# A change to a kernel

A Trainium2 kernel in raw Bass. Each change is traced through the code before it is run; then its result is given, and at the end why.

## The inputs

From the reference program:

~~~python
kernel_name = 'mk_adj_preln_d4_adj_r2_98d958'
~~~

The reference program's inputs, by name, type and shape:

~~~text
x: float32 [5120, 64]
adj: float32 [5120, 5120]
L0_gnn_W_u: float32 [64, 64]
L0_gnn_diag_u: float32 [2048]
L0_gnn_par_u: float32 [2]
L0_gnn_W_i: float32 [64, 64]
L0_gnn_diag_i: float32 [3072]
L0_gnn_par_i: float32 [2]
L0_gnn_ln_gamma: float32 [64]
L0_gnn_ln_beta: float32 [64]
L2_gnn_weights: float32 [4, 64, 64]
L2_gnn_bias: float32 [64]
L3_gnn_W: float32 [64, 64]
L3_gnn_b: float32 [64]
~~~

## The kernel

This version passes the check below. Parts that the changes do not touch are left out, as marked.

~~~python
import concourse.bass as bass
from concourse import mybir
from contextlib import ExitStack
import numpy as np
F32 = mybir.dt.float32
ALU = mybir.AluOpType
ACT = mybir.ActivationFunctionType
AX = mybir.AxisListType
P = 128
N = 5120
D = 64
U = 2048
B = 512
# ... lines 14 to 24 stand in the diff
EPS = 1e-5
RD = SUB * D
class Chain:
    def __init__(self, eng, sem):
        self.eng, self.sem, self.n = eng, sem, 0
# ... lines 30 to 33 left out
WEIGH = [5, None, None, 4, None]
# ... lines 35 to 37 left out
class Plan:
    def __init__(self):
        self.tiles = []
        self.step_tile = []
        self.rows = []
# ... lines 43 to 49 left out
        turns = set()
        covered = {(0, m): set() for m in range(NB)}
        for p in range(PASSES):
# ... lines 53 to 63 left out
            for m, k in seq:
                while ready[p, k] > len(self.step_tile) or \
                        left[m] == 1 and WEIGH[p] and len(self.step_tile) + WEIGH[p] in turns:
                    self.step_tile.append(None)
                step, n = len(self.step_tile), len(self.tiles)
                diagonal = k == m and left[m] == 1 and m != order[-1]
                fed = step + READY[p] if diagonal and p + 1 < PASSES else ready.get((p + 1, k), 1 << 30)
                dual = p + 1 < PASSES and fed <= step + LAG
                self.step_tile.append(n)
                self.tiles.append((p, m, k, dual))
                self.first_own.setdefault((p, m), n)
                self.last_own[p, m] = n
                if dual:
                    covered[p + 1, m].add(k)
                    self.duals_in.setdefault(max(step, fed), []).append(n)
                left[m] -= 1
                if left[m] == 0:
                    if WEIGH[p]:
                        turns.add(step + WEIGH[p])
                    self.row_no[p, m] = len(self.rows)
                    self.end_step[p, m] = step
                    self.ended.setdefault(step, []).append(len(self.rows))
                    self.rows.append((p, m))
# ... lines 87 to 90 left out
        turns = sorted((self.end_step[p, m] + WEIGH[p], self.row_no[p, m]) for (p, m) in self.rows if WEIGH[p])
        self.weigh_no = {r: q for q, (_, r) in enumerate(turns)}
        self.own_no, self.dual_no, count = {}, {}, 0
        last_dual_step = {}
        for s, n in enumerate(self.step_tile):
            if n is not None:
                count += 1
                self.own_no[n] = count
            for n in self.duals_in.get(s, []):
                count += 1
                self.dual_no[n] = count
                p, m, k, _ = self.tiles[n]
# ... lines 103 to 107 left out
        events = sorted((self.end_step[p, m] + d, -d, self.row_no[p, m], j)
                        for (p, m) in self.rows for j, d in enumerate(MAKE[p]))
        self.made_no = {(r, j): i + 1 for i, (_, _, r, j) in enumerate(events)}
        self.part_saved_in = {}
        for i, row in enumerate(self.dual_rows):
# ... lines 113 to 115 left out
    def bank(self, r):
        i = r - NB * (PASSES - 1)
        return r % OWN_BANKS if i < 0 else [1, 2, 0, 3, 4][i % (OWN_BANKS + DUAL_BANKS)]
    def used_no(self, n):
        return self.dual_no.get(n, self.own_no[n])
    def rows_at(self, step, delay, *passes):
        return [r for r in self.ended.get(step - delay, []) if self.rows[r][0] in passes]
    def turns_at(self, step, delay=0):
        return [r for r, (p, m) in enumerate(self.rows) if WEIGH[p] and self.end_step[p, m] + WEIGH[p] == step - delay]
def gnn_stack(nc, x_d, adj_d, wu_d, du_d, pu_d, wi_d, di_d, pi_d, gam_d, bet_d, w2_d, b2_d, w3_d, b3_d, out_d):
    plan = Plan()
    ctx = ExitStack()
    with ctx:
        def sb(name, shape, dt=F32, stack=ctx):
# ... lines 130 to 142 stand in the diff
        total = sb("total", [P, NT])
        rstd = sb("rstd", [P, NT])
        minus_half = sb("minus_half", [P, NT])
        gam = sb("gam", [P, D])
        bet = sb("bet", [P, D])
        b2 = sb("b2", [P, D])
        b3 = sb("b3", [P, D])
        w_in = sb("w_in", [D, 2, D])
        w0 = sb("w0", [D, D])
        fold_weigh = sb("fold_weigh", [P, 3, 2 * D])
        w3 = sb("w3", [D, D])
# ... lines 154 to 178 stand in the diff
        stored = [sem(f"stored{s}") for s in range(STAGED)]
# ... lines 180 to 189 stand in the diff
        t_done = sem("t_done")
        t_copied = sem("t_copied")
        t_turned = sem("t_turned")
        t_ready = sem("t_ready")
# ... lines 194 to 199 left out
        ego_copied = sem("ego_copied")
# ... lines 201 to 208 left out
        rows_ready = sem("rows_ready")
# ... lines 210 to 214 left out
        deg_ready = sem("deg_ready")
        dis_ready = sem("dis_ready")
        out_ready = sem("out_ready")
# ... lines 218 to 227 stand in the diff
        LN_START = [("start", m) for m in range(NB)]
        LN_H = [x for i in range(NB + 3) for x in ((("h", i),) if i < NB else ()) + ((("x", i - 3),) if i >= 3 else ())]
        LN_PASS = [(p, m) for p, m in plan.rows if p in (0, 3)]
        LN_NO = {x: i for i, x in enumerate(LN_START + LN_H + LN_PASS)}
        CENTRED_NO = {x: i for i, x in enumerate([x for x in LN_START + LN_H + LN_PASS if x[0] != "h"])}
# ... lines 233 to 247 stand in the diff
            return v[:, :].unsqueeze(1).broadcast_to(row_shape)
# ... lines 249 to 320 stand in the diff
                    if m >= 1:
                        pe.wait_ge(ego_copied, m)
                    for a in range(SUB):
                        last = nc.tensor.transpose(ego_turning[:, a * P:(a + 1) * P], S[:, m * SUB + a, :], ident[:, :])
                    last.then_inc(ego_turned, 1)
# ... lines 326 to 332 stand in the diff
                    for a in range(SUB):
                        last = nc.tensor.matmul(ego_product[:, a, :], ego_t[r % 2][0:D, a * P:(a + 1) * P],
                                                w_in[:, 0 if r * B < U else 1, :], start=True, stop=True)
                    last.then_inc(ego_mult, 1)
# ... lines 337 to 354 stand in the diff
                if i < NB:
                    pe.wait_ge(h_added, TOTAL_TILES - NB + i + 1)
                    if i >= 2:
                        pe.wait_ge(squared, LN_NO["h", i - 2] + 1)
                    for a in range(SUB):
                        last = nc.tensor.matmul(aux[i % 2][:, a * D:(a + 1) * D], h_acc[:, i, a * P:(a + 1) * P],
                                                fold_centred[:, :], start=True, stop=True)
                    last.then_inc(h_rows, 1)
                if i == NB:
                    pe.wait_ge(squared, LN_NO["h", NB - 1] + 1)
# ... lines 365 to 394 stand in the diff
                else:
                    pe.wait_ge(rows_ready, features_made(plan.row_no[p - 1, k], len(MAKE[p - 1]) - 1))
            for s in range(N_STEPS):
                if NB - 1 + s < END_STAGES:
                    end_of_layer(NB - 1 + s)
                n = plan.step_tile[s]
                if n is not None:
                    p, m, k, dual = plan.tiles[n]
                    pe.wait_ge(whole_in[slot(n)], 16 * (n // SLOTS + 1))
                    features_wait(p, k)
                    first, last_one = plan.first_own[p, m] == n, plan.last_own[p, m] == n
                    number = NB * p + (m if p % 2 == 0 else NB - 1 - m)
                    if first:
                        before = [r for r in range(number) if plan.bank(r) == plan.bank(number)]
                        if before:
                            pe.wait_ge(y_saved, before[-1] + 1)
                        elif plan.bank(number) >= OWN_BANKS:
                            pe.wait_ge(part_saved, len(plan.dual_rows))
                    multiply(FEATURES[p][:, of(k)], whole[slot(n)], own_bank[plan.bank(number)], first, last_one) \
                        .then_inc(multiplied, 1)
                for r in plan.rows_at(s, 1, *range(PASSES)):
                    pe.wait_ge(y_saved, r + 1)
                    p = plan.rows[r][0]
# ... lines 418 to 421 left out
                    for a in range(SUB):
                        turned_y = y_sb[r % 2][:, a * P:(a + 1) * P]
                        if p in (1, 2, 3):
                            last = nc.tensor.matmul(y_wide[:, a, :], turned_y, fold_weigh[:, p - 1, :], start=True, stop=True)
                        else:
                            last = nc.tensor.transpose(y_wide[:, a, :], turned_y, ident[:, :])
                    last.then_inc(y_rows, 1)
                for r in plan.turns_at(s):
                    q, (p, m) = plan.weigh_no[r], plan.rows[r]
                    pe.wait_ge(rows_ready, features_made(r, 0))
                    if q >= 1:
                        pe.wait_ge(feat_copied, q)
                    for a in range(SUB):
                        last = nc.tensor.transpose(aux[1][0:D, a * P:(a + 1) * P], SOURCE[p][:, m * SUB + a, :], ident[:, :])
                    last.then_inc(feat_turned, 1)
                for r in plan.turns_at(s, 1):
                    q, (p, m) = plan.weigh_no[r], plan.rows[r]
# ... lines 439 to 443 left out
                    for a in range(SUB):
                        last = nc.tensor.matmul(weighed[:, a, :], feat_t[q % 2][:, a * P:(a + 1) * P], WEIGHTS[p][:, :],
                                                start=True, stop=True)
                    last.then_inc(feat_mult, 1)
                for n in plan.duals_in.get(s, []):
                    p, m, k, _ = plan.tiles[n]
# ... lines 450 to 452 left out
                    first, last_one = plan.first_dual[row] == n, plan.last_dual[row] == n
                    if first and i >= 2:
                        pe.wait_ge(part_saved, i - 1)
                    multiply(FEATURES[p + 1][:, of(k)], whole[slot(n)], dual_bank[i % 2], first, last_one) \
                        .then_inc(multiplied, 1)
        @block.scalar
        def _(act):
            def square(row, v, out):
                if row[0] == "h":
                    act.wait_ge(h_rows, row[1] + 1)
                else:
                    act.wait_ge(centred, CENTRED_NO[row] + 1)
                nc.scalar.activation(out, v, ACT.Square).then_inc(squared, 1)
            def copy_ego(m):
# ... lines 467 to 502 stand in the diff
                    nc.scalar.activation(E[:, of(i), :], aux_rows[i % 2], ACT.Copy)
                    if i >= 2:
                        act.wait_ge(var_ready, LN_NO["h", i - 2] + 1)
                    square(("h", i), aux_rows[i % 2], sq[i % 2][:, :, :])
                if 0 <= i - 3 < NB:
# ... lines 508 to 529 stand in the diff
                for i in plan.part_saved_in.get(s, []):
                    p, m = plan.dual_rows[i]
                    act.wait_ge(multiplied, plan.dual_no[plan.last_dual[p, m]])
# ... lines 533 to 539 stand in the diff
                    if q >= 2:
                        act.wait_ge(feat_mult, q - 1)
                    nc.scalar.activation(feat_t[q % 2][:, :], aux[1][0:D, :], ACT.Copy).then_inc(feat_copied, 1)
                for r in plan.rows_at(s, 4, 4):
                    p, m = plan.rows[r]
# ... lines 545 to 550 left out
        def _(dve):
            chain = Chain(dve, dve_step)
            stt = nc.vector.scalar_tensor_tensor
            def centre(row, v, m, out):
                chain.step(nc.vector.tensor_reduce(total[:, of(m)], v, AX.X, ALU.add))
                stt(out, over_features(total[:, of(m)]), -1.0 / D, v, ALU.mult, ALU.add).then_inc(centred, 1)
            def variance(row, squares, m):
                dve.wait_ge(squared, LN_NO[row] + 1)
                chain.step(nc.vector.tensor_reduce(rstd[:, of(m)], squares, AX.X, ALU.add))
                nc.vector.tensor_scalar(rstd[:, of(m)], rstd[:, of(m)], 1.0 / D, EPS, ALU.mult, ALU.add).then_inc(var_ready, 1)
            def relu_norm(row, c, m, out):
                dve.wait_ge(pow_ready, LN_NO[row] + 1)
                return stt(out, c, 0.0, over_features(rstd[:, of(m)]), ALU.max, ALU.mult)
            def sum_rows(g, m):
# ... lines 565 to 573 stand in the diff
                    variance(("start", i - 1), sq[(i - 1) % 2][:, :, :], i - 1)
                if 0 <= i - 2 < NB:
# ... lines 576 to 584 stand in the diff
                    m = i - 4
# ... lines 586 to 593 stand in the diff
                    ins = nc.vector.tensor_copy(h_acc[:, m, :], acc[m % 2][:, :])
                else:
                    ins = nc.vector.tensor_tensor(h_acc[:, m, :], acc[m % 2][:, :], h_acc[:, m, :], ALU.add)
                ins.then_inc(h_added, 1)
            def end_of_layer(i):
                if 0 <= i - 1 < NB:
                    variance(("h", i - 1), sq[(i - 1) % 2][:, :, :], i - 1)
                if 0 <= i - 2 < NB:
                    m = i - 2
# ... lines 603 to 609 stand in the diff
            def group(g, followed=True):
                for m in range(NB):
# ... lines 612 to 628 stand in the diff
                if NB - 1 + s < END_STAGES:
                    end_of_layer(NB - 1 + s)
                for r in plan.rows_at(s, MAKE[3][1], 3):
                    p, m = plan.rows[r]
                    dve.wait_ge(feat_mult, plan.weigh_no[r] + 1)
                    g = F[:, of(m), :]
                    nc.vector.tensor_tensor(g, weighed, over_nodes(b3), ALU.add).then_inc(mult_read, 1)
                    dve.wait_ge(mult_read, plan.weigh_no[r] + 1)
                    dve.wait_ge(dis_ready, 1)
# ... lines 638 to 644 stand in the diff
                    p, m = plan.rows[r]
                    if p == 0:
                        dve.wait_ge(feat_mult, plan.weigh_no[r] + 1)
                        nc.vector.tensor_tensor(X[:, of(m), :], weighed, X[:, of(m), :], ALU.add).then_inc(mult_read, 1)
# ... lines 649 to 655 stand in the diff
                for r in plan.rows_at(s, 2, *range(PASSES)):
                    p, m = plan.rows[r]
                    dve.wait_ge(y_rows, r + 1)
                    if p == 0:
                        x = X[:, of(m), :]
# ... lines 661 to 667 stand in the diff
                    elif p == 2:
                        v = E[:, of(m), :]
                        stt(v, y_part, 2.0, v, ALU.mult, ALU.subtract).then_inc(rows_ready, 1)
                        nc.vector.tensor_tensor(X[:, of(m), :], y_weighed, X[:, of(m), :], ALU.add).then_inc(y_read, 1)
# ... lines 672 to 681 stand in the diff
                        chain.step(stt(o, o, 0.0, over_features(dis[:, of(m)]), ALU.max, ALU.mult))
                        if i >= 2:
                            dve.wait_ge(out_stored[i % 2], 16 * (i // 2))
                        nc.vector.tensor_tensor(out_rows[i % 2][:, :, :], o, X[:, of(m), :], ALU.add).then_inc(out_ready, 1)
                for r in plan.rows_at(s, 1, *range(PASSES)):
                    p, m = plan.rows[r]
# ... lines 688 to 690 left out
                    if (p, m) in DUAL_NO:
                        dve.wait_ge(part_saved, DUAL_NO[p, m] + 1)
                        ins = nc.vector.tensor_tensor(y_sb[r % 2][:, :], own_bank[plan.bank(r)], part[:, m, :], ALU.add)
                    else:
                        ins = nc.vector.tensor_copy(y_sb[r % 2][:, :], own_bank[plan.bank(r)])
                    ins.then_inc(y_saved, 1)
        @block.gpsimd
        def _(pool):
# ... lines 699 to 701 left out
            chain.step(op.memset(ident[:, :], 0.0))
            chain.step(op.memset(fold[:, :], 0.0))
            op.affine_select(out=ident[:, :], in_=ident[:, :], compare_op=ALU.not_equal, fill=1.0, base=0,
                             pattern=[[-1, P]], channel_multiplier=1).then_inc(made, 1)
            op.affine_select(out=fold[:, :], in_=fold[:, :], compare_op=ALU.not_equal, fill=1.0, base=0,
                             pattern=[[-1, D]], channel_multiplier=1).then_inc(made, 1)
            pool.wait_ge(made, 2)
            op.affine_select(out=fold[:, :], in_=fold[:, :], compare_op=ALU.not_equal, fill=1.0, base=-D,
                             pattern=[[-1, D]], channel_multiplier=1).then_inc(made, 1)
            pool.wait_ge(made, 3)
            op.tensor_scalar(fold_centred[:, :], fold[:, :], -1.0 / D, None, ALU.add).then_inc(made, 1)
            def raise_variances(rows):
                for row in rows:
                    pool.wait_ge(var_ready, LN_NO[row] + 1)
                    v = rstd[:, of(row[1])]
                    op.tensor_tensor(v, v, minus_half[:, 0:SUB], ALU.pow).then_inc(pow_ready, 1)
# ... lines 718 to 720 left out
            chain.step(op.tensor_tensor(X[:, :, :], X[:, :, :], R[:, :, :], ALU.add))
            chain.step(op.tensor_tensor(X[:, :, :], X[:, :, :], bet[:, :].unsqueeze(1).broadcast_to([P, NT, D]), ALU.add))
            chain.step(op.tensor_copy(fold_weigh[:, :, 0:D], fold[:, :].unsqueeze(1).broadcast_to([P, 3, D])))
# ... lines 724 to 728 left out
            for row in LN_H:
                raise_variances([row])
                if row[0] == "h":
                    m = row[1]
                    e, x = E[:, of(m), :], X[:, of(m), :]
                    pool.wait_ge(pow_ready, LN_NO[row] + 1)
                    chain.step(op.tensor_tensor(e, e, over_features(rstd[:, of(m)]), ALU.mult))
                    chain.step(op.tensor_tensor(e, e, over_nodes(gam), ALU.mult))
                    op.tensor_tensor(x, x, e, ALU.add).then_inc(x_ready, 1)
            pool.wait_ge(deg_ready, 1)
            chain.step(op.tensor_scalar(dis[:, :], dis[:, :], 1.0, None, ALU.add))
            chain.step(op.tensor_scalar(diag[:, :], dis[:, :], 0.0, None, ALU.is_equal))
            chain.step(op.tensor_tensor(dis[:, :], dis[:, :], diag[:, :], ALU.add))
            chain.step(op.tensor_tensor(dis[:, :], dis[:, :], minus_half[:, :], ALU.pow))
            chain.step(op.tensor_scalar(diag[:, :], diag[:, :], -1.0, 1.0, ALU.mult, ALU.add))
            op.tensor_tensor(dis[:, :], dis[:, :], diag[:, :], ALU.mult).then_inc(dis_ready, 1)
# ... lines 745 to 762 left out
~~~

## The check

Each version is built for the chip and then run in the instruction-level simulator with its race detector on. The run must end, and the outputs must be finite and agree with the reference within bounds. A version can fail by a data race, a semaphore race, a deadlock, NaN or inf, wrong values, a read of memory that it has not written, or a refusal by the build. The simulator fills memory that was never written with NaN and refuses most reads of bytes that still belong to an earlier tile. The race detector takes semaphore waits and drains, with what follows from them, as order. Queue order serves between TensorE's matmuls and transposes, except in the row-tile case below; on another engine it does not order a compute instruction's write after an earlier compute instruction's read, whatever the distance. It also counts as data races, when nothing orders them, two engines on one PSUM bank and 32-partition quadrant, reads included; two matmuls from different row tiles of one tiling mode into one bank and quadrant; and two Pool instructions in which different Q7 cores both read or both write the same 16 partitions, the cores being counted from each operand's start partition. A wait on an engine's compute instruction covers its earlier compute instructions. Most reads of SBUF or PSUM bytes last written under another tensor's name are refused, padding included.

## Change 1, to the kernel above

~~~diff
--- before.py
+++ after.py
@@ -14,11 +14,19 @@
 SUB = B // P
 NB = N // B
 NT = N // P
-HALVES = 2
-HS = SUB // HALVES
+CHUNKS = 6
+GW = CHUNKS * P
+NG = -(-N // GW)
+CHUNKS_LAST = NT - (NG - 1) * CHUNKS
+TURN_BANKS = 3
+TURN_EARLY = {7: 0, 9: 1}
+SUMS_AHEAD = 4
+X_PARTS = [(0, 2), (2, 5), (5, 10)]
 PASSES = 5
-STAGED = 5
-SLOTS = STAGED + NB
+STAGED = 2
+EARLY_SLOTS = 2
+LATE_SLOTS = 3
+SLOTS = EARLY_SLOTS + NB + LATE_SLOTS
 LAG = 7
 OWN_BANKS = 3
 DUAL_BANKS = 2
@@ -130,13 +138,14 @@
             return stack.enter_context(nc.sbuf_tensor(name, shape, dt))
         def sem(name):
             return ctx.enter_context(nc.semaphore(name))
-        adj_t = nc.dram_tensor("adj_t", (NB, NB, P, SUB, B), F32, kind="Internal").ap()
-        whole = [sb(f"whole{s}", [P, SUB, B]) for s in range(STAGED)]
+        adj_t = nc.dram_tensor("adj_t", (NB, P, NG, CHUNKS * B), F32, kind="Internal").ap()
+        staged = sb("staged", [P, STAGED * CHUNKS * B])
         X = sb("X", [P, NT, D])
         E = sb("E", [P, NT, D])
         R = sb("R", [P, NT, D])
-        t_cur = sb("t_cur", [P, SUB, D])
-        deg_part = sb("deg_part", [P, NT, NB])
+        t_cur = sb("t_cur", [P, CHUNKS, D])
+        t_t = sb("t_t", [P, GW])
+        deg_part = sb("deg_part", [P, NT, NG])
         dis = sb("dis", [P, NT])
         diag = sb("diag", [P, NT])
         par = sb("par", [P, 4])
@@ -154,25 +163,35 @@
         ident = sb("ident", [P, P])
         fold = sb("fold", [P, D])
         fold_centred = sb("fold_centred", [P, D])
-        cen = [sb(f"cen{i}", [P, SUB, D]) for i in range(2)]
+        cen = [t_t[:, i * RD:(i + 1) * RD].rearrange("p (a d) -> p a d", d=D) for i in range(2)]
         sq = [sb(f"sq{i}", [P, SUB, D]) for i in range(2)]
         with ExitStack() as early:
-            raw = sb("raw", [P, NB, SUB, B], F32, early)
-            h_acc = sb("h_acc", [P, NB, B], F32, early)
-            S = sb("S", [P, NT, D], F32, early)
-            ego_t = [sb(f"ego_t{i}", [P, B], F32, early) for i in range(2)]
-        whole += [sb(f"whole{STAGED + j}", [P, SUB, B]) for j in range(NB)]
-        part = sb("part", [P, NB, B])
+            raw_flat = sb("raw", [P, NB * SUB * GW], F32, early)
+            h_flat = sb("h_acc", [P, NB * B], F32, early)
+        raw = raw_flat[:, :].rearrange("p (m a k) -> p m a k", m=NB, a=SUB)
+        raw_last = raw_flat[:, 0:NB * SUB * CHUNKS_LAST * P].rearrange("p (m a k) -> p m a k", m=NB, a=SUB)
+        h_acc = h_flat[:, :].rearrange("p (m n) -> p m n", m=NB)
+        S = h_flat[:, 0:NT * D].rearrange("p (t d) -> p t d", d=D)
+        ego_t = [h_flat[0:D, NT * D + i * B:NT * D + (i + 1) * B] for i in range(2)]
+        diag_rows = h_flat[0:NT, NT * D + 2 * B:NT * D + 2 * B + P]
+        over_last = [sb(f"over_last{j}", [P, SUB, B]) for j in range(NB)]
+        over_wide = [sb(f"over_wide{j}", [P, SUB, B]) for j in range(EARLY_SLOTS)]
         F = sb("F", [P, NT, D])
         y_sb = [sb(f"y_sb{i}", [P, B]) for i in range(2)]
         feat_t = [sb(f"feat_t{i}", [D, B]) for i in range(2)]
+        part = sb("part", [P, NB, B])
+        over_staged = [staged[:, j * SUB * B:(j + 1) * SUB * B].rearrange("p (a n) -> p a n", n=B)
+                       for j in range(LATE_SLOTS)]
+        whole = [w[:, :, :] for w in over_wide + over_last] + over_staged
         out_rows = sq
-        turned = [ctx.enter_context(nc.psum_tensor(f"turned{h}", [P, HS, B], F32)) for h in range(HALVES)]
+        turned = [ctx.enter_context(nc.psum_tensor(f"turned{i}", [P, B], F32)) for i in range(TURN_BANKS)]
         acc = [ctx.enter_context(nc.psum_tensor(f"acc{i}", [P, B], F32)) for i in range(2)]
-        aux = [ctx.enter_context(nc.psum_tensor(f"aux{i}", [P, B], F32)) for i in range(2)]
-        dual_bank = [turned[1][:, 0, :], turned[1][:, 1, :]]
-        own_bank = [acc[0][:, :], acc[1][:, :], turned[0][:, 0, :]] + dual_bank
-        weighed = turned[0][:, 1, 0:RD].rearrange("p (a d) -> p a d", d=D)
+        t_acc = ctx.enter_context(nc.psum_tensor("t_acc", [P, 2, B], F32))
+        t_rows = ctx.enter_context(nc.psum_tensor("t_rows", [P, B], F32))
+        aux = [t_acc[:, 0, :], t_rows[:, :]]
+        dual_bank = [turned[1][:, :], turned[2][:, :]]
+        own_bank = [acc[0][:, :], acc[1][:, :], turned[0][:, :]] + dual_bank
+        weighed = t_acc[:, 1, 0:RD].rearrange("p (a d) -> p a d", d=D)
         aux_rows = [a[:, 0:RD].rearrange("p (a d) -> p a d", d=D) for a in aux]
         raw_in = [sem(f"raw_in{s}") for s in range(NB)]
         whole_in = [sem(f"whole_in{s}") for s in range(SLOTS)]
@@ -180,10 +199,13 @@
         early_in = sem("early_in")
         late_in = sem("late_in")
         weights_ready = sem("weights_ready")
-        x_in = sem("x_in")
+        x_in = [sem(f"x_in{i}") for i in range(len(X_PARTS))]
+        diag_in = sem("diag_in")
+        diag_turned = sem("diag_turned")
+        diag_ready = sem("diag_ready")
         made = sem("made")
-        half_turned = sem("half_turned")
-        half_copied = sem("half_copied")
+        chunk_turned = sem("chunk_turned")
+        chunk_copied = sem("chunk_copied")
         used = sem("used")
         deg_summed = sem("deg_summed")
         h_added = sem("h_added")
@@ -218,10 +240,10 @@
         out_stored = [sem(f"out_stored{i}") for i in range(2)]
         dve_step = sem("dve_step")
         pool_step = sem("pool_step")
-        adj_v = adj_d.rearrange("(m a p) (g k) -> p m a g k", a=SUB, p=P, k=B)
+        adj_v = adj_d.rearrange("(m a p) k -> p m a k", a=SUB, p=P)
         x_v = x_d.rearrange("(t p) d -> p t d", p=P)
         out_v = out_d.rearrange("(m a p) d -> p m a d", a=SUB, p=P)
-        adj_t_v = adj_t.rearrange("m k p a n -> p m k (a n)")
+        adj_t_v = adj_t.rearrange("m p g n -> m p (g n)")
         WEIGHTS = {0: w0, 3: w3}
         SOURCE = {0: E, 3: R}
         FEATURES = [R, E, F, E, F]
@@ -233,15 +255,24 @@
         def features_made(r, j):
             return NB + plan.made_no[r, j]
         def slot(n):
-            return (STAGED + n) % SLOTS
+            return n % SLOTS
+        def chunks(g):
+            return CHUNKS_LAST if isinstance(g, int) and g == NG - 1 else CHUNKS
+        def chunk_no(g, m, c):
+            return g * (NB * CHUNKS) + (m * chunks(g) + c)
+        def raw_of(g, m):
+            return raw_last[:, m] if isinstance(g, int) and g == NG - 1 else raw[:, m]
+        def staged_of(m):
+            return staged[:, (m % STAGED) * CHUNKS * B:(m % STAGED + 1) * CHUNKS * B]
+        def stores_before(g, m):
+            return g * (16 * NB // STAGED) + 16 * (m // STAGED)
         def of(m):
             return slice(m * SUB, (m + 1) * SUB)
         row_shape = [P, SUB, D]
         y_wide = aux[0][:, :].rearrange("p (a c) -> p a c", c=2 * D)
         y_part, y_weighed = y_wide[:, :, 0:D], y_wide[:, :, D:2 * D]
-        ego_turning = turned[0][0:D, 0, :]
-        ego_product = turned[1][:, 0, 0:RD].rearrange("p (a d) -> p a d", d=D)
-        t_t = ego_t[0]
+        ego_turning = acc[0][0:D, :]
+        ego_product = acc[1][:, 0:RD].rearrange("p (a d) -> p a d", d=D)
         def over_features(v):
             return v.unsqueeze(2).broadcast_to(row_shape)
         def over_nodes(v):
@@ -249,72 +280,95 @@
         N_STEPS = plan.steps
         END_STAGES = NB + 7
         DUAL_NO = {row: i for i, row in enumerate(plan.dual_rows)}
-        TOTAL_TILES = NB * NB
+        TOTAL_TILES = NG * NB
         block = ctx.enter_context(nc.Block())
         @block.sync
         def _(sp):
-            sp.dma_start(X[:, :, :], x_v).then_inc(x_in, 16)
-            for dst, src in ((diag[:, 0:U // P], du_d.rearrange("(t p) -> p t", p=P)),
-                             (diag[:, U // P:NT], di_d.rearrange("(t p) -> p t", p=P)),
-                             (par[:, 0:2], pu_d.partition_broadcast(P)), (par[:, 2:4], pi_d.partition_broadcast(P)),
-                             (w_in[:, 0, :], wu_d), (w_in[:, 1, :], wi_d)):
-                sp.dma_start(dst, src, allow_slow_non_contiguous=True).then_inc(early_in, 16)
-            for m in range(NB):
-                sp.dma_start(raw[:, m], adj_v[:, m, :, 0, :]).then_inc(raw_in[m], 16)
+            def load_x(i):
+                t = slice(X_PARTS[i][0] * SUB, X_PARTS[i][1] * SUB)
+                sp.dma_start(X[:, t, :], x_v[:, t, :]).then_inc(x_in[i], 16)
+            def load_first(m):
+                sp.dma_start(raw[:, m], adj_v[:, m, :, 0:GW]).then_inc(raw_in[m], 16)
+            load_x(0)
+            sp.dma_start(diag_rows[0:U // P, :], du_d.rearrange("(t p) -> t p", p=P)).then_inc(diag_in, 16)
+            sp.dma_start(diag_rows[U // P:NT, :], di_d.rearrange("(t p) -> t p", p=P)).then_inc(diag_in, 16)
+            sp.dma_start(w_in[:, 0, :], wu_d).then_inc(early_in, 16)
+            sp.dma_start(w_in[:, 1, :], wi_d).then_inc(early_in, 16)
+            load_x(1)
+            load_first(0)
+            load_x(2)
+            for m in range(1, NB):
+                load_first(m)
             def store(g, m):
-                sp.wait_ge(half_copied, g * (NB * 2) + (2 * m + 2))
-                src = whole[m % STAGED][:, :, :].rearrange("p a n -> p (a n)")
-                dst = adj_t_v[:, m, g] if isinstance(g, int) else \
-                    adj_t_v[:, m, bass.ds(g, 1), :].rearrange("p g n -> p (g n)")
-                sp.dma_start(dst, src).then_inc(stored[m % STAGED], 16)
+                sp.wait_ge(chunk_copied, chunk_no(g, m, chunks(g)))
+                width = chunks(g) * B
+                sp.dma_start(adj_t[m, :, g, 0:width], staged_of(m)[:, 0:width]).then_inc(stored[m % STAGED], 16)
             def load_next(g, m):
-                sp.wait_ge(half_turned, g * (NB * 2) + (2 * m + 2))
-                src = adj_v[:, m, :, g + 1, :] if isinstance(g, int) else \
-                    adj_v[:, m, :, bass.ds(g + 1, 1), :].rearrange("p a g k -> p a (g k)")
-                sp.dma_start(raw[:, m], src).then_inc(raw_in[m], 16)
+                sp.wait_ge(chunk_turned, chunk_no(g, m, chunks(g)))
+                sp.wait_ge(deg_summed, g * NB + (m + 1))
+                src = adj_v[:, m, :, (g + 1) * GW:(g + 1) * GW + chunks(g + 1) * P]
+                sp.dma_start(raw_of(g + 1, m), src).then_inc(raw_in[m], 16)
             def load_turned(n):
                 p, m, k, dual = plan.tiles[n]
-                sp.dma_start(whole[slot(n)][:, :, :].rearrange("p a n -> p (a n)"), adj_t_v[:, m, k]) \
+                sp.dma_start(whole[slot(n)].rearrange("p a n -> p (a n)"), adj_t_v[m, :, k * SUB * B:(k + 1) * SUB * B]) \
                     .then_inc(whole_in[slot(n)], 16)
             def group(g):
                 for m in range(NB):
                     load_next(g, m)
                     store(g, m)
-            group(0)
-            with sp.Fori(1, NB - 1) as g:
+            def first_load(n):
+                p, m, k, dual = plan.tiles[n]
+                g = ((k + 1) * SUB - 1) // CHUNKS
+                sp.wait_ge(stored[m % STAGED], stores_before(g, m) + 16)
+                load_turned(n)
+            for g in range(NG - 1):
                 group(g)
+            for n in range(EARLY_SLOTS):
+                first_load(n)
             for j in range(NB):
-                store(NB - 1, j)
-                sp.wait_ge(half_turned, (NB - 1) * (NB * 2) + (2 * j + 2))
-                sp.wait_ge(deg_summed, (NB - 1) * NB + j + 1)
-                p, m, k, dual = plan.tiles[j]
-                sp.wait_ge(stored[m % STAGED], 16 * (2 * k + m // STAGED + 1))
-                load_turned(j)
+                store(NG - 1, j)
+                sp.wait_ge(chunk_turned, chunk_no(NG - 1, j, CHUNKS_LAST))
+                sp.wait_ge(deg_summed, (NG - 1) * NB + j + 1)
+                first_load(EARLY_SLOTS + j)
             for s in range(STAGED):
                 sp.wait_ge(stored[s], 16 * TOTAL_TILES // STAGED)
-            for n in range(NB, len(plan.tiles)):
-                if n < SLOTS:
-                    sp.wait_ge(used, TOTAL_TILES - SLOTS + n + 1)
-                else:
+            sp.wait_ge(used, TOTAL_TILES)
+            for n in range(EARLY_SLOTS + NB, len(plan.tiles)):
+                if n >= SLOTS:
                     sp.wait_ge(multiplied, plan.used_no(n - SLOTS))
                 load_turned(n)
         @block.tensor
         def _(pe):
-            def multiply(v, tile, bank, start, stop):
-                for i in range(SUB):
+            def multiply(v, tile, bank, start, stop, count=SUB):
+                for i in range(count):
                     half = slice((i % 2) * D, (i % 2 + 1) * D)
                     last = nc.tensor.matmul(bank[half, :], v[:, i, :], tile[:, i, :],
-                                            start=start and i < 2, stop=stop and i >= SUB - 2)
+                                            start=start and i < 2, stop=stop and i >= count - 2)
                 return last
             def products_for_t(g, m):
                 pe.wait_ge(raw_in[m], g * 16 + 16)
-                for a in range(SUB):
-                    half = slice((a % 2) * D, (a % 2 + 1) * D)
-                    last = nc.tensor.matmul(aux[0][half, :], E[:, m * SUB + a, :], raw[:, m, a, :],
-                                            start=(m == 0 and a < 2), stop=(m == NB - 1 and a >= SUB - 2))
+                columns = chunks(g) * P // 2
+                for pair in range(0, SUB, 2):
+                    for h in range(2):
+                        for a in (pair, pair + 1):
+                            half = slice((a % 2) * D, (a % 2 + 1) * D)
+                            last = nc.tensor.matmul(t_acc[half, h, 0:columns], E[:, m * SUB + a, :],
+                                                    raw_of(g, m)[:, a, h * columns:(h + 1) * columns],
+                                                    start=(m == 0 and a < 2), stop=(m == NB - 1 and a >= SUB - 2))
                 if m == NB - 1:
                     last.then_inc(t_done, 1)
+            def turn_chunk(g, m, c):
+                q = chunk_no(g, m, c)
+                if not isinstance(g, int) or q >= TURN_BANKS:
+                    pe.wait_ge(chunk_copied, q - (TURN_BANKS - 1))
+                bank = turned[(m * chunks(g) + c) % TURN_BANKS]
+                for a in range(SUB):
+                    last = nc.tensor.transpose(bank[:, a * P:(a + 1) * P], raw_of(g, m)[:, a, c * P:(c + 1) * P],
+                                               ident[:, :])
+                last.then_inc(chunk_turned, 1)
             pe.wait_ge(made, 4)
+            pe.wait_ge(diag_in, 16 * 2)
+            nc.tensor.transpose(t_rows[:, 0:NT], diag_rows, ident[0:NT, 0:NT]).then_inc(diag_turned, 1)
             for m in range(NB + 2):
                 if m < NB:
                     pe.wait_ge(ego_ready, m + 1)
@@ -326,7 +380,7 @@
                 if 1 <= m <= NB:
                     r = m - 1
                     if r == 0:
-                        pe.wait_ge(early_in, 16 * 6)
+                        pe.wait_ge(early_in, 16 * 4)
                     pe.wait_ge(ego_copied, r + 1)
                     if r >= 1:
                         pe.wait_ge(e_ready, r)
@@ -337,18 +391,13 @@
                 if m >= 2:
                     pe.wait_ge(e_ready, m - 1)
                     products_for_t(0, m - 2)
-            def turn_half(g, m, h):
-                if not (isinstance(g, int) and g * NB + m == 0):
-                    pe.wait_ge(half_copied, g * (NB * 2) + (2 * m + h - 1))
-                for b in range(HS):
-                    for a in range(SUB):
-                        last = nc.tensor.transpose(turned[h][:, b, a * P:(a + 1) * P],
-                                                   raw[:, m % NB, a, (h * HS + b) * P:(h * HS + b + 1) * P], ident[:, :])
-                last.then_inc(half_turned, 1)
+                if m in TURN_EARLY:
+                    for c in range(CHUNKS):
+                        turn_chunk(0, TURN_EARLY[m], c)
             def turn_t(g):
                 pe.wait_ge(t_copied, g + 1)
-                for b in range(SUB):
-                    last = nc.tensor.matmul(aux[1][:, b * D:(b + 1) * D], t_t[:, b * P:(b + 1) * P], fold[:, :],
+                for b in range(chunks(g)):
+                    last = nc.tensor.matmul(t_rows[:, b * D:(b + 1) * D], t_t[:, b * P:(b + 1) * P], fold[:, :],
                                             start=True, stop=True)
                 last.then_inc(t_turned, 1)
             def end_of_layer(i):
@@ -365,30 +414,33 @@
             def group(g, followed=True):
                 first = isinstance(g, int) and g == 0
                 for m in range(NB):
-                    if m + 1 < NB or followed:
-                        pe.wait_ge(deg_summed, g * NB + (m + 2))
-                        turn_half(g, m + 1, 0)
-                        if m == 0:
-                            turn_t(g)
-                        turn_half(g, m + 1, 1)
+                    following = (g, m + 1) if m + 1 < NB else (g + 1, 0)
+                    turns = (m + 1 < NB or followed) and not (first and m == 0)
+                    if turns:
+                        for c in range(TURN_BANKS):
+                            turn_chunk(*following, c)
+                    if m == 0:
+                        turn_t(g)
+                    if turns:
+                        for c in range(TURN_BANKS, chunks(following[0])):
+                            turn_chunk(*following, c)
                     if m == 0:
                         pe.wait_ge(t_ready, g + 1)
-                    pe.wait_ge(half_copied, g * (NB * 2) + (2 * m + 2))
+                    pe.wait_ge(chunk_copied, chunk_no(g, m, chunks(g)))
                     if not (first and m < 2):
                         pe.wait_ge(h_added, g * NB + (m - 1))
-                    multiply(t_cur, whole[m % STAGED], acc[m % 2][:, :], True, True).then_inc(used, 1)
+                    tile = staged_of(m).rearrange("p (a n) -> p a n", n=B)
+                    multiply(t_cur, tile, acc[m % 2][:, :], True, True, chunks(g)).then_inc(used, 1)
                     if followed:
                         products_for_t(g + 1, m)
                     elif m >= 1:
                         end_of_layer(m - 1)
             pe.wait_ge(e_ready, NB)
-            pe.wait_ge(deg_summed, 1)
-            for h in range(HALVES):
-                turn_half(0, 0, h)
             group(0)
-            with pe.Fori(1, NB - 1) as g:
+            with pe.Fori(1, NG - 2) as g:
                 group(g)
-            group(NB - 1, followed=False)
+            group(NG - 2)
+            group(NG - 1, followed=False)
             def features_wait(p, k):
                 if p == 0:
                     pe.wait_ge(rows_ready, k + 1)
@@ -467,36 +519,45 @@
                 act.wait_ge(ego_turned, m + 1)
                 if m >= 2:
                     act.wait_ge(ego_mult, m - 1)
-                nc.scalar.activation(ego_t[m % 2][0:D, :], ego_turning, ACT.Copy).then_inc(ego_copied, 1)
+                nc.scalar.activation(ego_t[m % 2], ego_turning, ACT.Copy).then_inc(ego_copied, 1)
+            def copy_turned(g, m, some):
+                for c in some:
+                    act.wait_ge(chunk_turned, chunk_no(g, m, c + 1))
+                    if c == 0 and not (isinstance(g, int) and g * NB + m < STAGED):
+                        act.wait_ge(stored[m % STAGED], stores_before(g, m))
+                        act.wait_ge(used, g * NB + (m - STAGED + 1))
+                    nc.scalar.activation(staged_of(m)[:, c * B:(c + 1) * B], turned[(m * chunks(g) + c) % TURN_BANKS][:, :],
+                                         ACT.Copy).then_inc(chunk_copied, 1)
+            for i, src in ((0, pu_d), (2, pi_d)):
+                act.dma_start(par[:, i:i + 2], src.partition_broadcast(P)).then_inc(early_in, 16)
+            act.wait_ge(diag_turned, 1)
+            nc.scalar.activation(diag[:, :], t_rows[:, 0:NT], ACT.Copy).then_inc(diag_ready, 1)
             for m in range(NB + 2):
                 if m < NB:
                     square(("start", m), R[:, of(m), :], sq[m % 2][:, :, :])
                 if m >= 2:
                     copy_ego(m - 2)
+                if m - 2 in TURN_EARLY:
+                    copy_turned(0, TURN_EARLY[m - 2], range(CHUNKS))
             w123_v = w2_d[1:4].rearrange("k i o -> i k o")
             for dst, src in ((w3[:, :], w3_d), (w0[:, :], w2_d[0]),
                              (fold_weigh[0:D, :, D:2 * D], w123_v), (fold_weigh[D:2 * D, :, D:2 * D], w123_v),
                              (gam[:, :], gam_d.partition_broadcast(P)), (bet[:, :], bet_d.partition_broadcast(P)),
                              (b2[:, :], b2_d.partition_broadcast(P)), (b3[:, :], b3_d.partition_broadcast(P))):
                 act.dma_start(dst, src).then_inc(late_in, 16)
-            def copy_turned(g, m):
-                for h in range(HALVES):
-                    act.wait_ge(half_turned, g * (NB * 2) + (2 * m + h + 1))
-                    if h == 0 and not (isinstance(g, int) and g * NB + m < STAGED):
-                        act.wait_ge(stored[m % STAGED], g * (16 * NB // STAGED) + 16 * (m // STAGED))
-                        act.wait_ge(used, g * NB + (m - STAGED + 1))
-                    nc.scalar.activation(whole[m % STAGED][:, h * HS:(h + 1) * HS, :], turned[h][:, :, :],
-                                         ACT.Copy).then_inc(half_copied, 1)
             def copy_t(g):
                 act.wait_ge(t_done, g + 1)
                 if not isinstance(g, int) or g > 0:
                     act.wait_ge(t_turned, g)
-                nc.scalar.activation(t_t[:, :], aux[0][:, :], ACT.Copy).then_inc(t_copied, 1)
+                columns = chunks(g) * P // 2
+                nc.scalar.activation(t_t[:, 0:2 * columns].rearrange("p (h k) -> p h k", h=2), t_acc[:, :, 0:columns],
+                                     ACT.Copy).then_inc(t_copied, 1)
             def take_t(g):
                 act.wait_ge(t_turned, g + 1)
                 if not isinstance(g, int) or g > 0:
                     act.wait_ge(used, g * NB)
-                nc.scalar.activation(t_cur[:, :, :], aux_rows[1], ACT.Copy).then_inc(t_ready, 1)
+                rows = t_rows[:, 0:chunks(g) * D].rearrange("p (a d) -> p a d", d=D)
+                nc.scalar.activation(t_cur[:, 0:chunks(g), :], rows, ACT.Copy).then_inc(t_ready, 1)
             def end_of_layer(i):
                 if i < NB:
                     act.wait_ge(h_rows, i + 1)
@@ -508,22 +569,27 @@
                     m = i - 3
                     if m >= 2:
                         act.wait_ge(var_ready, LN_NO["x", m - 2] + 1)
-                    square(("x", m), E[:, of(m), :], cen[m % 2][:, :, :])
+                    square(("x", m), E[:, of(m), :], cen[m % 2])
             def group(g, followed=True):
-                take_t(g)
-                for m in range(1, NB + 1):
-                    if m < NB or followed:
-                        copy_turned(g, m)
-                    if not followed and m >= 2:
-                        end_of_layer(m - 2)
+                for m in range(NB):
+                    following = (g, m + 1) if m + 1 < NB else (g + 1, 0)
+                    turns = (m + 1 < NB or followed) and not (isinstance(g, int) and g == 0 and m == 0)
+                    if turns:
+                        copy_turned(*following, range(TURN_BANKS))
+                    if m == 0:
+                        take_t(g)
+                    if turns:
+                        copy_turned(*following, range(TURN_BANKS, chunks(following[0])))
+                    if not followed and m >= 1:
+                        end_of_layer(m - 1)
                 if followed:
                     copy_t(g + 1)
             copy_t(0)
-            copy_turned(0, 0)
             group(0)
-            with act.Fori(1, NB - 1) as g:
+            with act.Fori(1, NG - 2) as g:
                 group(g)
-            group(NB - 1, followed=False)
+            group(NG - 2)
+            group(NG - 1, followed=False)
             for s in range(N_STEPS):
                 if NB - 1 + s < END_STAGES:
                     end_of_layer(NB - 1 + s)
@@ -533,7 +599,7 @@
                     act.wait_ge(y_saved, plan.row_no[p - 1, m] + 1)
                     nc.scalar.activation(part[:, m, :], dual_bank[i % 2], ACT.Copy).then_inc(part_saved, 1)
                 for r in plan.rows_at(s, NORM[0], 0) + plan.rows_at(s, NORM[3], 3):
-                    square(plan.rows[r], cen[r % 2][:, :, :], sq[r % 2][:, :, :])
+                    square(plan.rows[r], cen[r % 2], sq[r % 2][:, :, :])
                 for r in plan.turns_at(s, 2):
                     q = plan.weigh_no[r]
                     act.wait_ge(feat_turned, q + 1)
@@ -565,9 +631,11 @@
                 dve.wait_ge(raw_in[m], g * 16 + 16)
                 out = deg_part[:, of(m), g] if isinstance(g, int) else \
                     deg_part[:, of(m), bass.ds(g, 1)].rearrange("p a g -> p (a g)")
-                nc.vector.tensor_reduce(out, raw[:, m], AX.X, ALU.add).then_inc(deg_summed, 1)
-            dve.wait_ge(x_in, 16)
+                nc.vector.tensor_reduce(out, raw_of(g, m), AX.X, ALU.add).then_inc(deg_summed, 1)
             for i in range(NB + 4):
+                for j, (first, _) in enumerate(X_PARTS):
+                    if i == first:
+                        dve.wait_ge(x_in[j], 16)
                 if i < NB:
                     centre(("start", i), X[:, of(i), :], i, R[:, of(i), :])
                 if 0 <= i - 1 < NB:
@@ -576,9 +644,10 @@
                     m = i - 2
                     chain.step(relu_norm(("start", m), R[:, of(m), :], m, R[:, of(m), :]))
                     if m == 0:
-                        dve.wait_ge(early_in, 16 * 6)
+                        dve.wait_ge(early_in, 16 * 4)
                         chain.step(nc.vector.tensor_tensor(par[:, 0:1], par[:, 0:1], par[:, 1:2], ALU.mult))
                         chain.step(nc.vector.tensor_tensor(par[:, 2:3], par[:, 2:3], par[:, 3:4], ALU.mult))
+                        dve.wait_ge(diag_ready, 1)
                     nc.vector.tensor_tensor(S[:, of(m), :], R[:, of(m), :], over_features(diag[:, of(m)]),
                                             ALU.mult).then_inc(ego_ready, 1)
                 if 0 <= i - 4 < NB:
@@ -586,8 +655,8 @@
                     dve.wait_ge(ego_mult, m + 1)
                     stt(E[:, of(m), :], ego_product, par[:, 0:1] if m * B < U else par[:, 2:3], R[:, of(m), :],
                         ALU.mult, ALU.add).then_inc(e_ready, 1)
-                    if m < NB - 1:
-                        sum_rows(0, m)
+            for m in range(SUMS_AHEAD):
+                sum_rows(0, m)
             def add_h(g, m):
                 dve.wait_ge(used, g * NB + (m + 1))
                 if isinstance(g, int) and g == 0:
@@ -603,7 +672,7 @@
                     dve.wait_ge(x_ready, m + 1)
                     centre(("x", m), X[:, of(m), :], m, E[:, of(m), :])
                 if 0 <= i - 4 < NB:
-                    variance(("x", i - 4), cen[(i - 4) % 2][:, :, :], i - 4)
+                    variance(("x", i - 4), cen[(i - 4) % 2], i - 4)
                 if 0 <= i - 5 < NB:
                     m = i - 5
                     relu_norm(("x", m), E[:, of(m), :], m, R[:, of(m), :]).then_inc(rows_ready, 1)
@@ -612,17 +681,21 @@
                     if m == 0 and not (isinstance(g, int) and g == 0):
                         dve.wait_ge(h_added, g * NB)
                     add_h(g, m)
-                    if m == 0:
+                    if isinstance(g, int) and g == 0:
+                        if SUMS_AHEAD + m < NB:
+                            sum_rows(0, SUMS_AHEAD + m)
+                    elif m == 0:
                         sum_rows(g, NB - 1)
-                    elif followed:
+                    if followed and m >= 1:
                         sum_rows(g + 1, m - 1)
                     if not followed and m >= 1:
                         end_of_layer(m - 1)
             group(0)
-            with dve.Fori(1, NB - 1) as g:
+            with dve.Fori(1, NG - 2) as g:
                 group(g)
+            group(NG - 2)
             dve.wait_ge(late_in, 16 * 8)
-            group(NB - 1, followed=False)
+            group(NG - 1, followed=False)
             dve.wait_ge(deg_summed, TOTAL_TILES)
             nc.vector.tensor_reduce(dis[:, :], deg_part[:, :, :], AX.X, ALU.add).then_inc(deg_ready, 1)
             for s in range(N_STEPS):
@@ -638,7 +711,7 @@
                     nc.vector.tensor_tensor(g, g, over_features(dis[:, of(m)]), ALU.mult).then_inc(rows_ready, 1)
                 for r in plan.rows_at(s, MAKE[3][0], 3):
                     p, m = plan.rows[r]
-                    relu_norm((p, m), cen[r % 2][:, :, :], m, R[:, of(m), :]).then_inc(rows_ready, 1)
+                    relu_norm((p, m), cen[r % 2], m, R[:, of(m), :]).then_inc(rows_ready, 1)
                 for r in plan.rows_at(s, NORM[3], 3):
                     variance(plan.rows[r], sq[r % 2][:, :, :], plan.rows[r][1])
                 for r in plan.turns_at(s, 2):
@@ -649,7 +722,7 @@
                         dve.wait_ge(mult_read, plan.weigh_no[r] + 1)
                 for r in plan.rows_at(s, MAKE[0][0], 0):
                     p, m = plan.rows[r]
-                    relu_norm((p, m), cen[r % 2][:, :, :], m, E[:, of(m), :]).then_inc(rows_ready, 1)
+                    relu_norm((p, m), cen[r % 2], m, E[:, of(m), :]).then_inc(rows_ready, 1)
                     chain.step(nc.vector.tensor_tensor(X[:, of(m), :], X[:, of(m), :], over_nodes(b2), ALU.add))
                 for r in plan.rows_at(s, NORM[0], 0):
                     variance(plan.rows[r], sq[r % 2][:, :, :], plan.rows[r][1])
@@ -661,7 +734,7 @@
                         chain.step(nc.vector.tensor_tensor(x, y_part, x, ALU.add))
                         nc.vector.tensor_tensor(x, y_weighed, x, ALU.add).then_inc(y_read, 1)
                         dve.wait_ge(y_read, r + 1)
-                        centre((p, m), x, m, cen[r % 2][:, :, :])
+                        centre((p, m), x, m, cen[r % 2])
                     elif p == 1:
                         nc.vector.tensor_copy(F[:, of(m), :], y_part).then_inc(rows_ready, 1)
                         nc.vector.tensor_tensor(X[:, of(m), :], y_weighed, X[:, of(m), :], ALU.add).then_inc(y_read, 1)
@@ -672,10 +745,10 @@
                     elif p == 3:
                         nc.vector.tensor_tensor(X[:, of(m), :], y_weighed, X[:, of(m), :], ALU.add).then_inc(y_read, 1)
                         dve.wait_ge(y_read, r + 1)
-                        centre((p, m), X[:, of(m), :], m, cen[r % 2][:, :, :])
+                        centre((p, m), X[:, of(m), :], m, cen[r % 2])
                     else:
                         i = r - 4 * NB
-                        o = cen[r % 2][:, :, :]
+                        o = cen[r % 2]
                         chain.step(nc.vector.tensor_tensor(o, y_part, F[:, of(m), :], ALU.add))
                         nc.vector.tensor_tensor(o, y_weighed, o, ALU.add).then_inc(y_read, 1)
                         dve.wait_ge(y_read, r + 1)
~~~

### Trace

1. The hunks, in order.
- Constants: CHUNKS=6, GW=768, NG=-(-5120//768)=7, CHUNKS_LAST=40-36=4, STAGED=2, SLOTS=2+10+3=15, SUMS_AHEAD=4.
- SBUF: `staged`, `t_cur` and `t_t` change; `raw` widens; `S`, `ego_t` and `diag_rows` become views of `h_flat`; `cen` becomes a view of `t_t`; late tiles overlay the early ones.
- PSUM: three `turned` banks, `t_acc` (two banks), `t_rows`, `acc`; `aux`, `weighed` and the ego banks are remapped.
- Semaphores: `x_in` list, `diag_*`, `chunk_turned`, `chunk_copied`.
- Sync: loads, stores and `load_next` are by 768-column group, with a new `deg_summed` wait; `adj_t` is relaid.
- Tensor: `products_for_t` in two banks, `turn_chunk` without the old `deg_summed` waits, early turns at m=7 and 9.
- Scalar: `copy_turned` by chunk, a diag copy, par DMAs.
- Vector: `sum_rows` calls move to SUMS_AHEAD and into group 0.

2. Space. Kept tiles: staged 24576, X/E/R 30720, t_cur 1536, t_t 3072, deg_part 1120, dis+diag 320, par 16, total/rstd/minus_half 480, gam/bet/b2/b3 1024, w_in 512, w0 256, fold_weigh 1536, w3 256, ident 512, fold and fold_centred 512, sq 2048. The sum is 68496. Early: raw 10·4·768·4=122880, h_flat 20480. The total is 211856 bytes. The Trainium skill's SBUF page gives about 208 KiB usable, so about 1,000 bytes remain. Late tiles: 81920+16384+10240+4096+4096+20480=137216, below the early 143360. PSUM is 3+2+2+1=8 banks. It fits.

3. Chunk counters. Groups 0 to 5 have 60 chunks each, and 60%3=0, so `(m * chunks(g) + c) % TURN_BANKS` continues q%3 across groups. In group 6, q=360+4m+c, and 360%3=0. The wait `chunk_copied, q - 2` frees the bank last used by q-3. These counts agree.

4. Do the early turns deadlock? At PE m=7, chunk 3 of (0,0) waits on ACT copies, done at ACT m=9 after `copy_ego(7)`, which needs ego_turned 8, given earlier in PE m=7. At PE m=9, ACT m=11 needs ego_turned 10, also earlier. ACT's square of ("start", 9) needs DVE i=8, which needs ego_mult 5, from PE m=5. No cycle.

5. Overlays in `h_flat`. S takes columns 0 to 2559, ego_t 2560 to 3583, diag_rows 3584 to 3711 of 5120. `add_h` overwrites these only after `used`, which follows PE's transposes and the ego matmuls on PE, and those waited on ACT's copies. The diag transpose has 40 rows and `ident[0:NT, 0:NT]`, legal; `diag_in` reaches 32 before it. Closed.

6. `raw_last[m]` is bytes 8192m to 8192(m+1), which lies under raw slices up to m of group 5. `load_next(5, m)` waits for chunk_turned of (5,m), which on PE follows products_for_t(5,m), and for deg_summed 50+m+1. Does 50+m+1 mean sums of group 5 through m? That depends on the order of DVE's sums, taken next.

7. DVE sums by hand. Before group 0, `for m in range(SUMS_AHEAD)` gives (0,0) to (0,3): count 4. In group(0), each trip does `add_h`, then `sum_rows(0, SUMS_AHEAD + m)` while 4+m<10, then `if followed and m >= 1: sum_rows(g + 1, m - 1)`.
- m=0: (0,4) is 5.
- m=1: (0,5) is 6, (1,0) is 7.
- m=2: (0,6) is 8, (1,1) is 9.
- m=3: (0,7) is 10, (1,2) is 11.
- m=4: (0,8) is 12, (1,3) is 13.
- m=5: (0,9) is 14, (1,4) is 15.
- m=6 to 9: (1,5) to (1,8) are 16 to 19.
Group 1 opens with (1,9) as 20. From there each sum (g,m) is number 10g+m+1, so step 6 closes. In group 0 the numbering is off from m=6 on.

8. The wait in question: `sp.wait_ge(deg_summed, g * NB + (m + 1))` in `load_next(0, 6)` is for 7. Increment 7 is (1,0); the sum of (0,6) is increment 8. The load that follows writes `raw[:, 6]` with group 1, and `nc.vector.tensor_reduce(out, raw_of(g, m), ...)` for (0,6) reads those same bytes. For m=7 the wait is 8 and 10 is needed; for m=8, 9 against 12; for m=9, 10 against 14.

9. Does another wait order them? `load_next(0, 6)` also waits chunk_turned 42, PE's turn of (0,6), which happens in PE group 0 trip m=5 before that trip's multiply. The last DVE wait PE has passed is in trip m=4: `pe.wait_ge(h_added, g * NB + (m - 1))`, which is 3, meaning add_h(0,2). On DVE, add_h(0,2) comes just before the sum of (0,6), so h_added 3 does not cover it. The turn's own `chunk_copied` waits lead to ACT, whose waits are `stored` and `used` 5, the multiply of m=4; that again gives h_added 3. The preceding SP steps, store(0,5) and load_next(0,5), wait for chunk_copied and deg_summed 6. No path reaches the sum of (0,6).

10. Was this order kept before? PE used to do `pe.wait_ge(deg_summed, g * NB + (m + 2))` before `turn_half(g, m + 1, 0)`, and the old sums ran in plain order, so the load's half_turned wait carried it. Those PE waits are removed, and the replacement on SP counts an order that group 0 no longer has.

11. Would time hide it? PE's turns of (0,6) take several ACT copies, so DVE may often have read in time, and numbers may come out right. The detector goes by waits, and none covers this read.

12. Remaining places. `t_acc` halves hold 384 columns each, within one bank. `cen` over `t_t`: ACT's first write there follows `take_t(6)`'s wait on t_turned 7, after PE's last read of t_t. Over_wide (bytes 81920 to 98304) is loaded after group(5) on SP, whose last waits cover all turns and sums of group 5. Over_staged loads follow the `stored` waits and `used` 70. These close.

13. Weighing. One fault stands: the DMA into raw[6] (then 7, 8, 9) for group 1 is not ordered after DVE's reduction of group 0's same bytes. It is present on every schedule as a missing order, first met at `load_next(0, 6)`. No deadlock, space or build fault was found ahead of it. The forecast is a data race.

Verdict before the run: it fails with a data race (chance of passing: 7 in 100).

### Result

The version failed with a data race.

~~~text
RaceCondition: Single-core race (core 0)
WRITE(raw) without proper synchronization with prior op READ(raw) which is DVE instruction #83, but this WRITE is only synchronized with DVE instructions through #82. The current op is SDMA packets on HWDGE queue of SP (qSPDynamicHW) engines 0,1,2,3,4,5,6,7,8,9,10,11,12,13,14,15 (#29 on engine 0).
Prior Instruction I-7825 : DVE TensorReduce wait:S[raw_in6]>=16 out=[dt.float32@deg_part_set+168:[[280, 128], [7, 4]]] in=[dt.float32@raw_set+18432:[[30720, 128], [768, 4], [1, 768]]] op=AluOpType.add axis=AxisListType.X  update:S[deg_summed]++1
Current Instruction I-101 :  SP DMACopy wait:S[deg_summed]>=7 out=[dt.float32@raw_set+18432:[[30720, 128], [768, 4], [1, 768]]] in=[dt.float32@in_adj_dram_set+15729408:[[5120, 128], [655360, 4], [1, 768]]] queue=qSPDynamicHW mode=Copy oob_is_err=True cce_op=AluOpType.bypass single_packet=False ant_dge_precooked=True  update:S[raw_in6]+=16
~~~

## Trying a fix

Steps 7 to 9 found this fault. DVE instruction #83 is increment 8, the sum of (0,6), and #82 is add_h(0,2); the DMA into raw, update raw_in6, waits for deg_summed>=7, the sum of (1,0), and so does not cover #83. A repair can count 8, 10, 12 and 14 for m=6 to 9.

~~~diff
--- before.py
+++ after.py
@@ -306,5 +306,6 @@
             def load_next(g, m):
                 sp.wait_ge(chunk_turned, chunk_no(g, m, chunks(g)))
-                sp.wait_ge(deg_summed, g * NB + (m + 1))
+                ahead = max(0, m - SUMS_AHEAD - 1) if g == 0 else 0
+                sp.wait_ge(deg_summed, g * NB + (m + 1) + ahead)
                 src = adj_v[:, m, :, (g + 1) * GW:(g + 1) * GW + chunks(g + 1) * P]
                 sp.dma_start(raw_of(g + 1, m), src).then_inc(raw_in[m], 16)
~~~

The waits for (0,6) to (0,9) become 8, 10, 12 and 14, exactly the numbers of their sums. Sum 14 needs only group 1's loads into raw 0 to 3 and used 6, all reached before load_next(0, 9) has its chunk_turned 60, so no deadlock arises. Group 1's sums are at most 10+m+1, so its waits hold. The main risk is a second fault, hidden so far in the large overlays. Chance of passing: 83 in 100.

The patched version passed the check.

The run confirms the count for group 0: each load into raw 6 to 9 now waits for the sum of its tile (not run on a chip). The patch cures the fault, and group 1's waits and the early sums stay as they were. It gives up a little freedom: load_next(0, 9) also waits for sums (1,0) to (1,3), which come before increment 14. DVE's order in group(0) is the other place to mend.

## Why change 1 failed

The rule, from the check, is that a DMA's write must be ordered after an engine's earlier read of the same bytes by semaphore waits or drains, with what follows from them; the Trainium skill's overview likewise says engines synchronize only through semaphores. Before the change, PE waited on `deg_summed` before `turn_half`, with the sums in plain order. On a chip the DMA could overwrite a tile still being summed and spoil a degree (not run); timing may hide it.

The trace in hindsight. The forecast of a data race was right, and steps 7 to 9 decided it. The result also shows that the build accepts the kernel. The patched version, which differs only in this count, passed, so in the simulator nothing that steps 2 to 6 and 12 cleared hid a second fault. The shortfalls at m=7 to 9 were not reported, since the run stopped at the first race; the patch changes their counts too, and no run tested them alone.

To carry over. When a change reorders the instructions that increment a counting semaphore, run the new order by hand and check that each wait's count still reaches the increment it needs; a larger count also covers it, as group 1's waits for (1,0) to (1,3) do. When a wait is moved to another engine, check what its old place ordered besides.
